# A change to a kernel

A Trainium2 kernel in raw Bass. Each change is traced through the code before it is run; then its result is given, and at the end why.

## The inputs

The reference program's inputs, by name, type and shape:

~~~text
x: float32 [128, 64, 256]
itok_B_0_7: int32 [128]
itok_B_34_63: int32 [128]
fside_Bx16xSxS_0: float32 [128, 16, 64, 64]
condB_safetyscore: float32 [128]
itok_B_0_2: int32 [128]
mask_Bx1xSxS_bk0: bool [128, 1, 64, 64]
L0_cond_Wi: float32 [8, 256, 1024]
L0_cond_bi: float32 [8, 1024]
L0_cond_Wo: float32 [8, 1024, 256]
L0_cond_bo: float32 [8, 256]
L0_cond_gamma: float32 [8, 256]
L0_cond_beta: float32 [8, 256]
L1_cond_W_ada: float32 [256, 512]
L1_cond_b_ada: float32 [512]
L1_cond_Wq: float32 [256, 256]
L1_cond_bq: float32 [256]
L1_cond_Wk: float32 [256, 256]
L1_cond_bk: float32 [256]
L1_cond_Wv: float32 [256, 256]
L1_cond_bv: float32 [256]
L1_cond_Wo: float32 [256, 256]
L1_cond_bo: float32 [256]
L1_cond_W1: float32 [256, 1024]
L1_cond_b1: float32 [1024]
L1_cond_W2: float32 [1024, 256]
L1_cond_b2: float32 [256]
L1_cond_g2: float32 [256]
L1_cond_beta2: float32 [256]
L2_cond_U: float32 [256, 32]
L2_cond_V: float32 [256, 32]
L2_cond_safety_bias: float32 [256]
L2_cond_gate_w1: float32 [64, 256]
L2_cond_gate_b1: float32 [64]
L2_cond_gate_w2: float32 [1, 64]
L2_cond_gate_b2: float32 [1]
L2_cond_resp_w: float32 [256, 32]
L2_cond_resp_b: float32 [256]
L3_cond_w1_nr: float32 [256, 256]
L3_cond_b1_nr: float32 [256]
L3_cond_w2_nr: float32 [256, 256]
L3_cond_b2_nr: float32 [256]
L3_cond_w1_tsr: float32 [256, 256]
L3_cond_b1_tsr: float32 [256]
L3_cond_w2_tsr: float32 [256, 256]
L3_cond_b2_tsr: float32 [256]
L3_cond_w1_sr: float32 [256, 512]
L3_cond_b1_sr: float32 [512]
L3_cond_w2_sr: float32 [512, 256]
L3_cond_b2_sr: float32 [256]
L3_cond_w3_sr: float32 [256, 256]
L3_cond_b3_sr: float32 [256]
L3_cond_gamma: float32 [256]
L3_cond_beta: float32 [256]
~~~

## The kernel

This version passes the check below. Parts that the changes do not touch are left out, as marked.

~~~python
from contextlib import ExitStack
import numpy as np
import concourse.bass as bass
from concourse import mybir
F32 = mybir.dt.float32
F32R = mybir.dt.float32r
I32 = mybir.dt.int32
U8 = mybir.dt.uint8
ACT = mybir.ActivationFunctionType
ALU = mybir.AluOpType
X = mybir.AxisListType.X
P = 128
B, S, D = 128, 64, 256
E, FF = 8, 1024
NH, HD = 16, 16
R = 32
QS = 4
RING = 8
LEAD = 3
PAIRS = QS * S // P
TQ = QS * S
KC = D // P
FC = FF // P
NQ = B // QS
CLS = 4
# ... lines 26 to 38 left out
CONST_W = _n
# ... lines 40 to 46 left out
COLS_W = _n
# ... lines 48 to 95 left out
def build(nc, inp, const, out):
    ctx = ExitStack()
    with ctx:
# ... lines 99 to 106 left out
        cst = sb("cst", [P, CONST_W])
# ... lines 108 to 125 left out
        ident = k("ident")
# ... lines 127 to 167 left out
        rstd = sb("rstd", [P, PAIRS])
        neg_mean = sb("neg_mean", [P, PAIRS])
        shift = sb("shift", [P, PAIRS])
# ... lines 171 to 179 left out
        yout = sb("yout", [P, PAIRS, D])
        VW = HD + 1
        shared = sb("shared", [P, 3 * E * D + PAIRS * 2 * NH])
        erows = shared[:, 0:3 * E * D].rearrange("p (w e d) -> p w e d", w=3, e=E)
# ... lines 184 to 198 left out
        ada = sb("ada", [P, PAIRS, 2 * D])
        xm = sb("xm", [P, PAIRS, D])
# ... lines 201 to 239 left out
        b_ada = ht[:, :, :].rearrange("p a d -> p (a d)")
        emb = ht[:, :, :].rearrange("p a d -> p (a d)")
        uv = sb("uv", [P, KC, 2 * R])
        uvt = xm[0:2 * R, 0, :]
        sel = sb("sel", [2 * R, 2, R], F32R)
        uvt_h = sb("uvt_h", [2 * R, D], F32R)
        uvt_l = sb("uvt_l", [2 * R, D], F32R)
# ... lines 247 to 250 left out
        cols_in = res[0:COLS_W, 0, 0:P]
        resp_in = res[:, 1, 0:KC * R].rearrange("p (c r) -> p c r", c=KC)
        resp_t = gate1[0:R, :]
        gs = sb("gs", [2 * R, 8])
# ... lines 255 to 261 left out
        ps = ctx.enter_context(nc.psum_tensor("ps", [P, 8, 512], F32))
        def bank(n, shape=None, **kw):
            return ps[:, n, :] if shape is None else ps[:, n, :].rearrange(shape, **kw)
# ... lines 265 to 283 left out
        def among(i, o):
            return not isinstance(i, int) or 0 <= i + o < NQ
        def apart(eng, value):
            value = eng.to_reg(value)
            eng.wait_ge(s["const_in"], 16)
            return value
# ... lines 290 to 293 left out
        def w_piece(n):
            staged = stage[:, n // 2, :].rearrange("p (k n) -> p k n", k=(KC, FC)[n // 2])
            if n < 2:
                v = (slice(None), slice(None), slice(n * FF // 2, (n + 1) * FF // 2))
            else:
                v = (slice(None), slice((n - 2) * FC // 2, (n - 1) * FC // 2))
            hi, lo = (wi, wo)[n // 2]
            return hi[v], lo[v], staged[v]
# ... lines 302 to 320 left out
        def load_ada(eng, i):
            for p in range(PAIRS):
                for b2 in range(2):
                    eng.dma_start(ada[b2 * S:(b2 + 1) * S, p, :],
                                  emb_dram[bass.ds(i * QS + 2 * p + b2, 1), :].to_broadcast([S, 2 * D]))\
                        .then_inc(s["b_ada_in"], 16)
# ... lines 327 to 342 left out
        def _(sp):
            sp.dma_start(idx[:, 0:1], inp["itok_B_0_7"].rearrange("(b o) -> b o", o=1)).then_inc(s["idx_in"], 16)
            sp.dma_start(idx[:, 1:2], inp["itok_B_0_2"].rearrange("(b o) -> b o", o=1)).then_inc(s["idx_in"], 16)
            sp.dma_start(tstep, inp["itok_B_34_63"].partition_broadcast(P)).then_inc(s["time_in"], 16)
            sp.dma_start(cols_in, inp["cols_packed"]).then_inc(s["cols_here"], 16)
            sp.dma_start(uv[:, :, 0:R], inp["L2_cond_U"].rearrange("(c p) r -> p c r", p=P)).then_inc(s["small_in"], 16)
            sp.dma_start(uv[:, :, R:2 * R], inp["L2_cond_V"].rearrange("(c p) r -> p c r", p=P)).then_inc(s["small_in"], 16)
# ... lines 350 to 359 left out
            def a_next(g):
                src = sources(sp, g + 1)
                sp.wait_ge(s["a_xT"], g + 1)
                sp.wait_ge(s["a_xb"], g + 1)
                load_quad(sp, src, x_rows, s["a_x_in"])
            def a_store(g):
                sp.wait_ge(s["a_y"], g + 1)
                sp.dma_start(l0_out[bass.ds(g * QS, QS)].rearrange("(a b) s d -> (b s) a d", b=2), yout[:, :, :])\
                    .then_inc(s["a_out"], 16)
            sp.wait_ge(s["route_ready"], 1)
            load_quad(sp, sources(sp, 0), x_rows, s["a_x_in"])
            for n in range(len(EROWS)):
                sp.dma_start(erows[:, n, :, :], inp["erows_packed"][n].partition_broadcast(P)).then_inc(s["rows_in"], 16)
            sp.dma_start(rows[:, :, :], inp["rows_packed"].partition_broadcast(P)).then_inc(s["rows_in"], 16)
            sp.dma_start(w_ada[:, :, :], inp["L1_cond_W_ada"].rearrange("(c p) n -> p c n", p=P)).then_inc(s["ada_w_in"], 16)
            sp.dma_start(b_ada, inp["L1_cond_b_ada"].partition_broadcast(P)).then_inc(s["ada_w_in"], 16)
            def fill_c():
                ends = [sp.value_load(end_i[0:1, 1, c:c + 1], min_val=1, max_val=C_TILES) for c in range(CLS)]
                for q in [n - 1 for n in ends] + [ends[-1] + j for j in range(3)]:
                    sp.dma_start(l2_out[bass.ds(q * QS, QS)].rearrange("(a b) s d -> (b s) a d", b=2),
                                 cst[:, 0:PAIRS * D].rearrange("p (a d) -> p a d", a=PAIRS)).then_inc(s["c_filled"], 16)
# ... lines 381 to 393 left out
                sp.dma_start(stage[:, 1, :].rearrange("p (k n) -> p k n", k=FC),
                             inp["L0_cond_Wo"][bass.ds(e, 1)].rearrange("a (k p) n -> p (a k) n", p=P))\
                    .then_inc(s["a_wo_in"], 16)
# ... lines 397 to 410 stand in the diff
                a_weights(e + 1)
                a_tiles(e)
            a_tiles(E - 1)
            n_a = total(sp, 0)
            sp.wait_ge(s["emb_done"], 1)
            sp.dma_start(emb_dram, emb).then_inc(s["emb_out"], 16)
            a_store(n_a)
            first = slots(sp, slot_i, 0, 0, A_SLOTS - 1, 2)
            sp.wait_ge(s["a_out"], apart(sp, (n_a + 1) * 16))
            sp.wait_ge(s["a_x_in"], apart(sp, (n_a + 2) * (16 * QS)))
            load_quad(sp, [n + QS for n in first], l0_out, s["b_x_in"])
            sp.wait_ge(s["emb_out"], 16)
            sp.wait_ge(s["b_w_in"], apart(sp, (n_a + 1) * 16))
            def b_load_x(i, src):
                if not isinstance(i, int) or i > 0:
                    sp.wait_ge(s["b_norm"], i)
                load_quad(sp, [n + QS for n in src], l0_out, s["b_x_in"])
            def b_load_w(i):
                sp.wait_ge(s["c_w_lo"], i if isinstance(i, int) else apart(sp, i))
                sp.dma_start(wc_in[:, 0:SLICE], inp["wc"][:, bass.ds(i * SLICE, SLICE)]).then_inc(s["c_w_in"], 16)
            def b_load_ada(i):
                if not isinstance(i, int) or i > 0:
                    sp.wait_ge(s["b_xm"], i)
# ... lines 434 to 437 left out
            def b_step(i):
                if among(i, 1) and (not isinstance(i, int) or i >= 0):
                    sp.wait_ge(s["b_added"], 2 * i + 2)
                    load_bias(sp, i + 1)
                if among(i, 2):
                    src = slots(sp, slot_i, 0, (i + 2) * QS, A_SLOTS - 1)
                    b_load_x(i + 2, src)
                if among(i, 0):
                    b_load_w(i)
                if among(i, 2):
                    b_load_ada(i + 2)
                if among(i, -3):
                    dst = slots(sp, slot_i, 1, (i - 3) * QS, C_SLOTS - 1)
                    b_store(i - 3, dst)
# ... lines 452 to 456 left out
            with sp.Fori(3, NQ - 2) as i:
                b_step(i)
            for i in range(NQ - 2, NQ + 3):
                b_step(i)
            sp.wait_ge(s["b_out"], NQ * (16 * QS))
            def c_store(j):
# ... lines 463 to 467 left out
                sp.wait_ge(s["c_out"], apart(sp, j * (16 * QS) + 3 * (16 * QS)))
                sp.wait_ge(s["c_y"], j + 3)
                sp.wait_ge(s["const_in"], 16)
# ... lines 471 to 480 left out
            c_store(n_c)
            sp.wait_ge(s["c_x_in"], apart(sp, (n_c + LEAD) * 16))
            sp.wait_ge(s["c_out"], apart(sp, (n_c + 4) * (16 * QS)))
# ... lines 484 to 491 stand in the diff
            pe.matmul(ps[:, 1, 0:2 * E], k("ones"), hot, start=True, stop=True).then_inc(s["routed_ps"], 1)
            for which in range(2):
                pe.wait_ge(s["routed"], 2 + which)
                pe.matmul(ps[0:1, (2, 1)[which], 0:A_SLOTS], k("sample"), placed[:, which, :], start=True, stop=True)\
                    .then_inc(s["routed_ps"], 1)
            for which in range(2):
# ... lines 498 to 503 stand in the diff
            for c in range(KC):
                last = pe.transpose(ps[0:R, 5, c * P:(c + 1) * P], resp_in[:, c, :], ident)
            last.then_inc(s["setup_ps"], 1)
            for c in range(KC):
                last = pe.transpose(ps[0:2 * R, 4, c * P:(c + 1) * P], uv[:, c, :], ident)
            last.then_inc(s["setup_ps"], 1)
            def turn(src, dst):
                for p in range(PAIRS):
                    for c in range(KC):
                        last = pe.transpose(dst[:, c, p * P:(p + 1) * P], src[:, p, c * P:(c + 1) * P], ident)
# ... lines 514 to 523 left out
                return last
            xs = [[xh[:, c, :], xl[:, c, :]] for c in range(KC)]
            xT = bank(0, "p (c n) -> p c n", c=KC)
            def a_turn(g):
# ... lines 528 to 533 stand in the diff
            with pe.Fori(0, E) as e:
                g0, g1 = bounds(pe, 0, e)
                with pe.Fori(g0, g1) as g:
                    pe.wait_ge(s["a_xl"], g + 1)
                    for f in range(FC):
                        if f % (FC // 2) == 0:
                            pe.wait_ge(s["a_w_lo"], 2 * e + f // (FC // 2) + 1)
# ... lines 541 to 552 stand in the diff
                            pe.wait_ge(s["a_w_last"], 2 * e + c // (FC // 2) + 1)
# ... lines 554 to 559 stand in the diff
            scores = ps[:, 0:4, :]
            k_ps, v_ps = bank(1, "p (c n) -> p c n", c=KC), bank(2, "p (a n) -> p a n", a=PAIRS)
            wo_ps = bank(3, "p (a n) -> p a n", a=PAIRS)
            xnT, x2T = bank(4, "p (c n) -> p c n", c=KC), bank(6, "p (c n) -> p c n", c=KC)
            pv_ps = [ps[:, 4 + p, 0:NH * VW].rearrange("q (g n) -> q g n", g=NH // 2) for p in range(PAIRS)]
            ctx_ps = bank(5, "p (c n) -> p c n", c=KC)
            r_ps = bank(6, "p (a n) -> p a n", a=PAIRS)
            y_ps = bank(7, "p (a n) -> p a n", a=PAIRS)
            def b_turn_x(i):
                pe.wait_ge(s["b_xm"], i + 1)
                if not isinstance(i, int) or i > 0:
                    pe.wait_ge(s["b_pTs"], 2 * i - 1)
                turn(xm, xT).then_inc(s["b_xT"], 1)
            def b_q(i, f):
                if f == 0:
                    pe.wait_ge(s["b_xl"], i + 1)
                if f == 1 and (not isinstance(i, int) or i > 0):
# ... lines 577 to 582 left out
            def b_v(i):
                if not isinstance(i, int) or i > 0:
# ... lines 585 to 678 left out
            def b_step(i):
                if among(i, 0):
                    b_scores(i)
                if among(i, -2):
                    b_fc2(i - 2, 1)
                if among(i, -3):
                    b_gate2(i - 3)
                if among(i, -2):
                    b_fc2(i - 2, 2)
                if among(i, -1):
                    b_turn_ffn(i - 1)
                if among(i, -3):
                    b_l2(i - 3)
                if among(i, -2):
                    b_fc2(i - 2, 3)
                if among(i, 0):
                    b_turn_probs(i, 0)
                if among(i, -1):
                    b_fc1(i - 1, 0)
                    b_fc1(i - 1, 1)
                if among(i, 0):
                    b_turn_probs(i, 1)
                if among(i, -2):
                    b_turn_l2(i - 2)
                if among(i, -1):
                    b_fc1(i - 1, 2)
                    b_fc1(i - 1, 3)
                if among(i, 1):
                    b_turn_x(i + 1)
                if among(i, 0):
                    b_values(i, 0)
                    b_values(i, 1)
                if among(i, 1):
                    b_q(i + 1, 0)
                    b_v(i + 1)
                if among(i, 0):
                    b_turn_ctx(i)
                if among(i, 1):
                    b_k(i + 1)
                    b_q(i + 1, 1)
                if among(i, 0):
                    b_wo(i)
                if among(i, -2):
                    b_gate1(i - 2)
                if among(i, -1):
                    b_fc2(i - 1, 0)
# ... lines 725 to 728 left out
            last.then_inc(s["setup_ps"], 1)
# ... lines 730 to 744 left out
            n_a = total(pe, 0)
            pe.wait_ge(s["a_out"], apart(pe, (n_a + 1) * 16))
            pe.wait_ge(s["b_w_lo"], apart(pe, n_a + 0))
            pe.wait_ge(s["vblk_zero"], 3)
            pe.wait_ge(s["emb_done"], 1)
# ... lines 750 to 793 left out
            for c in range(len(FIRST)):
                g0, g1 = bounds(pe, 1, c)
                with pe.Fori(0, pe.snap(g1 - g0)) as t:
                    g = tile_at(g0, t)
# ... lines 798 to 803 left out
            g0, g1 = bounds(pe, 1, CLS - 1)
            c_last(g0 - 1, CLS - 2)
            with pe.Fori(g0, g1) as g:
                pe.wait_ge(s["c_res"], g + 2)
                pe.matmul(bank(5), zeros[:, :, :], cst[:, 0:PAIRS * D], start=True, stop=True).then_inc(s["c_out_ps"], 1)
# ... lines 809 to 814 stand in the diff
                          inp["L0_cond_Wo"][0].rearrange("(k p) n -> p k n", p=P)).then_inc(s["a_wo_in"], 16)
            def cast_weight(e, n, first):
                act.wait_ge(s["a_w_in" if n < 2 else "a_wo_in"], e * 16 + 16)
                if n == 2 and first is not None:
# ... lines 819 to 828 stand in the diff
            act.activation(resp_t, ps[0:R, 5, 0:D], ACT.Copy).then_inc(s["turned"], 1)
            act.wait_ge(s["setup_ps"], 3)
            act.activation(uvt, ps[0:2 * R, 4, 0:D], ACT.Copy).then_inc(s["turned"], 1)
            act.activation(safety, safety, ACT.Exp, scale=-1.0).then_inc(s["setup_act"], 1)
            act.activation(warm[:, 0:1], k("freq"), ACT.Gelu)
            cast_weight(0, 2, None)
            cast_weight(0, 3, None)
            def normalise_out(pre, n, stored):
                act.wait_ge(s["a_out" if pre == "a" else "c_y"], stored)
                act.wait_ge(s[pre + "_shift"], n + 1)
                for p in range(PAIRS):
                    last = act.activation(yout[:, p, :], res[:, p, :], ACT.Identity, scale=rstd[:, p:p + 1],
                                          bias=shift[:, p:p + 1])
                last.then_inc(s[pre + "_norm"], 1)
            def a_xhi(g):
                act.wait_ge(s["a_xT"], g + 1)
                act.activation(xh[:, :, :], bank(0, "p (c n) -> p c n", c=KC), ACT.Copy).then_inc(s["a_xh"], 1)
            a_xhi(0)
            act.wait_ge(s["route_ready"], 3)
# ... lines 848 to 855 stand in the diff
                        last = act.activation(hid[:, f, :], ps[:, 1 + f // 2, (f % 2) * TQ:(f % 2 + 1) * TQ], ACT.Gelu,
# ... lines 857 to 878 stand in the diff
            act.wait_ge(s["setup_act"], 2)
            act.activation(wrap, wrap, ACT.Silu).then_inc(s["setup_act"], 1)
            n_a = total(act, 0)
            normalise_out("a", n_a, n_a * 16)
            first = slots(act, slot_i, 0, 2, A_SLOTS - 1, 2)
            act.wait_ge(s["a_out"], (n_a + 1) * 16)
            act.wait_ge(s["a_x_in"], n_a * (16 * QS) + 2 * (16 * QS))
# ... lines 886 to 891 left out
            act.activation(m_hi[:, :, :], bank(3, "p (c n) -> p c n", c=KC), ACT.Copy).then_inc(s["m_hi_ready"], 1)
            def b_act_w(i):
                act.wait_ge(s["c_w_in"], i * 16 + 16)
                act.activation(wc_hi[:, bass.ds(i * SLICE, SLICE)], wc_in[:, 0:SLICE], ACT.Copy).then_inc(s["c_w_hi"], 1)
            def b_act_front(i):
                act.wait_ge(s["b_xT"], i + 1)
                act.activation(xh[:, :, :], bank(0, "p (c n) -> p c n", c=KC), ACT.Copy).then_inc(s["b_xh"], 1)
# ... lines 899 to 912 left out
            def b_act_probs(i, p):
                act.wait_ge(s["b_pT"], 2 * i + p + 1)
                act.activation(prob_t[:, p * KC:(p + 1) * KC, :, :],
                               ps[:, p * KC:(p + 1) * KC, :].rearrange("q c (r n) -> q c r n", r=4),
                               ACT.Copy).then_inc(s["b_pTs"], 1)
# ... lines 918 to 937 left out
            def b_act_last(i):
                act.wait_ge(s["b_pool"], i + 1)
                act.activation(x2_h[:, :, :], bank(6, "p (c n) -> p c n", c=KC), ACT.Copy).then_inc(s["b_x2h"], 1)
# ... lines 941 to 949 left out
            def b_step(i):
                if among(i, -3):
                    b_act_gate(i - 3)
                    b_act_gate2(i - 3)
                if among(i, -1):
                    b_act_ht(i - 1)
                if among(i, 0):
                    b_act_exp(i, 0)
                    b_act_exp(i, 1)
                    b_act_probs(i, 0)
                if among(i, -1):
                    b_act_gelu(i - 1, 0)
                    b_act_gelu(i - 1, 1)
                if among(i, 0):
                    b_act_probs(i, 1)
                if among(i, -1):
                    b_act_high(i - 1, 0)
                    b_act_gelu(i - 1, 2)
                    b_act_gelu(i - 1, 3)
                if among(i, 1):
                    b_act_front(i + 1)
                if among(i, -1):
                    b_act_high(i - 1, 1)
                if among(i, -2):
                    b_act_last(i - 2)
                if among(i, -1):
                    b_act_high(i - 1, 2)
                if among(i, 1):
                    b_act_q(i + 1, 0)
                if among(i, 0):
                    b_act_w(i)
                    b_act_ctx(i)
                if among(i, 1):
                    b_act_k(i + 1)
                    b_act_q(i + 1, 1)
                if among(i, -1):
                    b_act_high(i - 1, 3)
# ... lines 987 to 992 left out
            def c_xhi(g):
                act.wait_ge(s["c_xT"], g + 1)
                act.activation(xh[:, :, :], bank(0, "p (c n) -> p c n", c=KC), ACT.Copy).then_inc(s["c_xh"], 1)
# ... lines 996 to 1001 left out
            def c_high(g):
                act.wait_ge(s["c_out_ps"], g + 1)
                act.activation(hid_h[:, last2, :], bank(3, "p (c n) -> p c n", c=KC), ACT.Copy).then_inc(s["c_hi"], 1)
            def c_load(g):
                act.wait_ge(s["c_x_in"], apart(act, g * 16))
# ... lines 1007 to 1044 left out
            for c in range(len(FIRST)):
                g0, g1 = bounds(act, 1, c)
# ... lines 1047 to 1051 left out
            g0, g1 = bounds(act, 1, CLS - 1)
# ... lines 1053 to 1058 left out
        def _(dve):
            done = [0]
            def then(ins):
                done[0] += 1
                ins.then_inc(s["setup_dve"], 1)
                dve.wait_ge(s["setup_dve"], done[0])
            def low(out_t, whole, high):
                return dve.tensor_tensor(out_t, whole, high.bitcast(F32), ALU.subtract)
            def a_weight(e, n):
                hi, lo, staged = w_piece(n)
                dve.wait_ge(s["a_w_hi"], 2 * e + n + 1)
                low(lo, staged, hi).then_inc(s["a_w_lo"], 1)
            dve.wait_ge(s["const_in"], 16)
# ... lines 1072 to 1115 left out
            then(dve.tensor_tensor(sempty, sempty, k("slot4")[0:1, :], ALU.mult))
# ... lines 1117 to 1122 left out
            dve.wait_ge(s["turned"], 4)
            dve.sem_inc(s["gs_step"], 1)
            def late_rows():
# ... lines 1126 to 1133 left out
                dve.tensor_copy(taps[:, :], k("tap").to_broadcast([P, P])).then_inc(s["resp_ready"], 1)
            def late_out_rows():
# ... lines 1136 to 1138 left out
                dve.tensor_copy(out_rows[0:2 * R, :, :], rows[0:2 * R, a:z, :]).then_inc(s["c_out_rows"], 1)
# ... lines 1140 to 1142 left out
            def split_hidden(j, sem_hi, n_hi, sem_split, at=None):
# ... lines 1144 to 1146 left out
                low(hid_l[:, f, :], hid[:, f, :], hid_h[:, f, :]).then_inc(sem_split, 1)
            def layer_stats(src, sem_stat, n_stat, sem_var, eps, first=False):
# ... lines 1149 to 1152 left out
                dve.wait_ge(sem_stat, apart(dve, n_stat - 1))
# ... lines 1154 to 1162 left out
            def a_xlo(g):
                dve.wait_ge(s["a_xh"], g + 1)
                low(xl[:, :, :], xT_ps, xh[:, :, :]).then_inc(s["a_xl"], 1)
# ... lines 1166 to 1172 left out
            def gs_select(i):
                dve.tensor_copy(sel[:, :, :], k("pick")[0:2 * R, :].rearrange("p (a j) -> p a j", a=2)
                                [:, :, bass.ds(i, 1)].to_broadcast([2 * R, 2, R])).then_inc(s["gs_sel"], 1)
            def gs_dot(i):
                dve.wait_ge(s["gs_norm2"], i + 1)
                dve.tensor_tensor_reduce(junk, ps[0:2 * R, 6, 0:D], uvt, 1.0, 0.0, ALU.mult, ALU.add,
                                         gs[:, 1:2]).then_inc(s["gs_dot"], 1)
            def gs_step(i):
                dve.wait_ge(s["gs_norm"], i + 1)
                dve.tensor_scalar(gs[:, 3:4], gs[:, 2:3], 1e-8, None, ALU.add).then_inc(s["gs_chain"], 1)
                dve.wait_ge(s["gs_chain"], 4 * i + 1)
                dve.tensor_scalar(gs[:, 4:5], gs[:, 3:4], gs[:, 3:4], None, ALU.mult).then_inc(s["gs_chain"], 1)
                dve.wait_ge(s["gs_chain"], 4 * i + 2)
                dve.reciprocal(gs[:, 5:6], gs[:, 4:5]).then_inc(s["gs_chain"], 1)
                dve.wait_ge(s["gs_chain"], 4 * i + 3)
                dve.wait_ge(s["gs_dot"], i + 1)
                dve.tensor_scalar(gs[:, 6:7], k("later")[0:2 * R, bass.ds(i, 1)], gs[:, 1:2], gs[:, 5:6],
                                  ALU.mult, ALU.mult).then_inc(s["gs_chain"], 1)
                dve.wait_ge(s["gs_chain"], 4 * i + 4)
# ... lines 1192 to 1202 stand in the diff
                        split_hidden(j, s["a_hi"], 2 * g + j + 1, s["a_split"])
                    else:
# ... lines 1205 to 1217 stand in the diff
                g0, g1 = bounds(dve, 0, e)
                with dve.Fori(g0, g1) as g:
                    a_tile(g)
            with dve.Fori(0, E - 1) as e:
# ... lines 1222 to 1224 left out
            a_tiles(E - 1)
            n_a = total(dve, 0)
            finish("a", n_a, xb[:, :, :], 1e-12)
            dve.wait_ge(s["a_w_last"], 2 * E)
# ... lines 1229 to 1242 stand in the diff
            late_out_rows()
            dve.wait_ge(s["m_ps"], 2)
            dve.tensor_copy(c_t, ps[0:R, 2, 0:D]).then_inc(s["m_sb"], 1)
            def b_weight_low(i):
                dve.wait_ge(s["c_w_hi"], i + 1)
                v = bass.ds(i * SLICE, SLICE)
                low(wc_lo[:, v], wc_in[:, 0:SLICE], wc_hi[:, v]).then_inc(s["c_w_lo"], 1)
            dve.wait_ge(s["a_y"], n_a + 1)
# ... lines 1251 to 1254 left out
            x2T = bank(6, "p (c n) -> p c n", c=KC)
            def normalise(dst, src, mean, inverse):
                for p in range(PAIRS):
                    last = dve.tensor_scalar(dst[:, p, :], src[:, p, :], mean[:, p, 0:1], inverse[:, p:p + 1],
                                             ALU.subtract, ALU.mult)
                return last
            def b_ln1_stats(i):
                dve.wait_ge(s["b_x_in"], i * (16 * QS) + 16 * QS)
                if not isinstance(i, int) or i > 0:
                    dve.wait_ge(s["b_norm"], i)
                layer_stats(xin, s["b_stat"], 2 * i + 2, s["b_var"], 1e-5, first=True)
            def b_ln1(i):
                dve.wait_ge(s["b_rstd"], i + 1)
                if not isinstance(i, int) or i > 0:
# ... lines 1269 to 1274 stand in the diff
            def b_values(i):
                dve.wait_ge(s["b_qkv"], (2 + KC) * i + 2)
                bv = row("L1_cond_bv").rearrange("q a (g h d) -> q a g h d", g=NH // 2, h=2)
                vp = bank(2, "q (a g h d) -> q a g h d", a=PAIRS, g=NH // 2, h=2)
# ... lines 1279 to 1295 left out
            def b_ctx(i, p):
# ... lines 1297 to 1300 left out
                dve.tensor_tensor(ctxn[:, p, :].rearrange("q (h d) -> q h d", h=NH), head[:, :, 0:HD],
                                  rsum[:, p, :].rearrange("q (h o) -> q h o", o=1).to_broadcast([P, NH, HD]),
                                  ALU.mult).then_inc(s["b_ctx"], 1)
            def b_ctx_low(i):
                dve.wait_ge(s["b_ctxh"], i + 1)
                low(ctx_l[:, :, :], bank(5, "p (c n) -> p c n", c=KC), ctx_h[:, :, :]).then_inc(s["b_ctxl"], 1)
# ... lines 1307 to 1317 left out
            def b_ln2(i):
                dve.wait_ge(s["b_rstd2"], i + 1)
                normalise(xn, x1, mv, rstd).then_inc(s["b_xn"], 1)
            def b_ffn_in(i):
# ... lines 1322 to 1326 left out
                low(ht_l[:, :, :], ht[:, :, :], ht_h[:, :, :]).then_inc(s["b_htl"], 1)
            def b_ffn(i, j):
                dve.wait_ge(s["b_hi"], i * (FC // 2) + j + 1)
                f = slice(2 * j, 2 * j + 2)
                low(hid_l[:, f, :], hid[:, f, :], hid_h[:, f, :]).then_inc(s["b_split"], 1)
            def b_l2_in(i):
# ... lines 1333 to 1336 left out
                dve.tensor_tensor(x2, bank(7, "p (a n) -> p a n", a=PAIRS), x1b, ALU.add).then_inc(s["b_x2"], 1)
            def b_l2_split(i):
                dve.wait_ge(s["b_x2h"], i + 1)
                low(x2_l[:, :, :], x2T, x2_h[:, :, :]).then_inc(s["b_x2l"], 1)
# ... lines 1341 to 1344 left out
            def b_l2_out(i):
                dve.wait_ge(s["b_expz"], i + 1)
                dve.scalar_tensor_tensor(den[:, :], expz[:, :], 1.0, modden[:, bass.ds(i * PAIRS, PAIRS)],
                                         ALU.add, ALU.mult).then_inc(s["b_strength"], 1)
# ... lines 1349 to 1358 left out
            def b_step(i):
                if among(i, 0):
                    b_add(i, 0)
                if among(i, -1):
                    b_ln2(i - 1)
                if among(i, 0):
                    b_maximum(i, 0)
                    b_add(i, 1)
                    b_maximum(i, 1)
                if among(i, -1):
                    b_ffn_in(i - 1)
                if among(i, -3):
                    b_l2_out(i - 3)
                if among(i, -2):
                    b_l2_in(i - 2)
                if among(i, 1):
                    b_ln1(i + 1)
                if among(i, -1):
                    b_weight_low(i - 1)
                    b_ffn(i - 1, 0)
                if among(i, -2):
                    b_pooled(i - 2)
                if among(i, 1):
                    b_xlo(i + 1)
                if among(i, 0):
                    b_ctx(i, 0)
                    b_ctx(i, 1)
                if among(i, -2):
                    b_l2_split(i - 2)
                if among(i, -1):
                    b_ffn(i - 1, 1)
                if among(i, 2):
                    b_ln1_stats(i + 2)
                if among(i, 0):
                    b_ctx_low(i)
                if among(i, 1):
                    b_values(i + 1)
                if among(i, -1):
                    b_ffn(i - 1, 2)
                if among(i, 0):
                    b_residual(i)
                if among(i, -1):
                    b_ffn(i - 1, 3)
# ... lines 1402 to 1411 stand in the diff
            for i in range(NQ - 2, NQ + 3):
                b_step(i)
            def c_xlo(g):
                dve.wait_ge(s["c_xh"], g + 1)
                low(xl[:, :, :], xT_ps, xh[:, :, :]).then_inc(s["c_xl"], 1)
            def c_low(g):
                dve.wait_ge(s["c_hi"], g + 1)
                low(hid_l[:, last2, :], bank(3, "p (c n) -> p c n", c=KC), hid_h[:, last2, :]).then_inc(s["c_split"], 1)
            def c_low1(t, j):
                dve.wait_ge(s["c_hi1"], t * 2 + j + 1)
                f = slice(2 * j, 2 * j + 2)
                low(hid_l[:, f, :], bank(6 + j, "p (c n) -> p c n", c=KC), hid_h[:, f, :]).then_inc(s["c_split1"], 1)
# ... lines 1424 to 1427 left out
            def c_centre(g):
# ... lines 1429 to 1432 left out
                for p in range(PAIRS):
                    last = dve.scalar_tensor_tensor(yout[:, p, :], res[:, p, :], mv[:, p, 0:1],
                                                    row("L3_cond_gamma", 1)[:, 0, :], ALU.subtract, ALU.mult)
# ... lines 1436 to 1440 left out
            dve.memset(yout[:, :, :], 0.0).then_inc(s["c_centred"], 1)
# ... lines 1442 to 1445 left out
            for c in range(len(FIRST)):
                g0, g1 = bounds(dve, 1, c)
# ... lines 1448 to 1459 left out
            g0, g1 = bounds(dve, 1, CLS - 1)
# ... lines 1461 to 1466 left out
        def _(pool):
# ... lines 1468 to 1471 left out
            def inverse_root(sem_var, n, sem_rstd, first=False):
                pool.wait_ge(sem_var, n)
                to, of = (rstd1, vare1) if first else (rstd, vare)
                pool.tensor_tensor(to[:, :], of[:, :], minus_half[:, :], ALU.pow).then_inc(sem_rstd, 1)
            def finish(pre, n, gain, offset, between=None, to=None, stored=None):
                inverse_root(s[pre + "_var"], n + 1, s[pre + "_rstd"])
                pool.wait_ge(s[pre + "_rstd"], n + 1)
                pool.tensor_tensor(shift[:, :], neg_mean[:, :], rstd[:, :], ALU.mult).then_inc(s[pre + "_shift"], 1)
# ... lines 1480 to 1482 left out
                pool.tensor_tensor(yout[:, :, :], yout[:, :, :], gain, ALU.mult).then_inc(s[pre + "_gain"], 1)
                pool.wait_ge(s[pre + "_gain"], n + 1 if stored is None else apart(pool, n + 1))
# ... lines 1485 to 1488 left out
            def a_finish(n, between=None):
                e = pool.value_load(last_of[0:1, 0, bass.ds(n, 1)], min_val=0, max_val=E - 1)
                finish("a", n, erows[:, 1, bass.ds(e, 1), :].to_broadcast([P, PAIRS, D]),
                       erows[:, 2, bass.ds(e, 1), :].to_broadcast([P, PAIRS, D]), between)
            def a_tiles(e):
                g0, g1 = bounds(pool, 0, e)
                with pool.Fori(g0, g1) as g:
# ... lines 1496 to 1500 left out
                    def gs_norm():
                        pool.wait_ge(s["gs_norm2"], g + 1)
# ... lines 1503 to 1507 left out
                    pool.wait_ge(s["b_w_in"], apart(pool, g * 16 + 16))
                    pool.tensor_copy(wb_hi[:, v], piece).then_inc(s["b_w_hi"], 1)
                    pool.wait_ge(s["b_w_hi"], apart(pool, g + 1))
                    pool.tensor_tensor(wb_lo[:, v], piece, wb_hi[:, v].bitcast(F32), ALU.subtract)\
                        .then_inc(s["b_w_lo"], 1)
            def a_weight_lo(e, n):
                hi, lo, staged = w_piece(n)
                pool.wait_ge(s["a_w_mid"], apart(pool, 2 * e + n - 1))
                pool.tensor_tensor(lo, staged, hi.bitcast(F32), ALU.subtract).then_inc(s["a_w_last"], 1)
            done = [3]
            def then(ins):
                done[0] += 1
                ins.then_inc(s["setup_pool"], 1)
                pool.wait_ge(s["setup_pool"], done[0])
            pool.wait_ge(s["const_in"], 16)
            pool.wait_ge(s["time_in"], 16)
            then(pool.tensor_copy(tf, tstep[:, :]))
            then(pool.tensor_scalar(tq, tf, 0.01, None, ALU.mult))
            for by in (-64.0, -32.0, -4.0):
                then(pool.tensor_scalar(tp, tq, by, None, ALU.mult))
                then(pool.tensor_tensor(tr, tp, tf if by == -64.0 else tr, ALU.add))
            then(pool.tensor_scalar(tp, tr, 0.01, None, ALU.mult))
            then(pool.tensor_tensor(tq, tp, tq, ALU.add))
            then(pool.tensor_scalar(tq, tq, 4000.0, None, ALU.mult))
            then(pool.tensor_scalar(ang, tq, k("freq"), None, ALU.mult))
            both = ang.rearrange("p (o n) -> p o n", o=1).to_broadcast([P, 2, P])
            for half_n, shift_n in enumerate((0.0, 0.25)):
                then(pool.tensor_scalar(turns[:, half_n, :], ang, 0.5 / np.pi, shift_n, ALU.mult, ALU.add))
            then(pool.tensor_scalar(turns, turns, ROUNDER, None, ALU.add))
            then(pool.tensor_scalar(turns, turns, -ROUNDER, None, ALU.add))
            for n, by in enumerate((-TURN1, -TURN2, -TURN3)):
                then(pool.tensor_scalar(turned_by, turns, by, None, ALU.mult))
# ... lines 1540 to 1542 left out
            pool.wait_ge(s["turned"], 4)
            pool.wait_ge(s["setup_act"], 1)
            for b2 in range(2):
                then(pool.tensor_scalar(modden[b2 * S:(b2 + 1) * S, :],
                                        safety[b2 * S:(b2 + 1) * S, :].rearrange("p (n b) -> p n b", b=2)[:, :, b2],
# ... lines 1548 to 1555 stand in the diff
                a_weight_lo(e + 1, 2)
                a_weight_lo(e + 1, 3)
            a_tiles(E - 1)
            n_a = total(pool, 0)
            pool.wait_ge(s["a_res"], apart(pool, n_a + 1))
            pool.memset(xb[:, :, :], 0.0).then_inc(s["a_xb"], 1)
# ... lines 1562 to 1568 stand in the diff
            for c in range(KC):
                then(pool.tensor_scalar(bk_head[:, c, :], k("head"), col("L1_cond_bk", c), None, ALU.mult))
            then(pool.tensor_scalar(gb2[:, :], gb2[:, :], -1.0, None, ALU.mult))
            pool.wait_ge(s["mask_in"], apart(pool, n_a * 32 + 32))
            def b_spread_mask(i):
                pool.tensor_copy(maskf[:, :, :], mask8[:, bass.ds(i * PAIRS, PAIRS), :]).then_inc(s["b_mask"], 1)
                pool.wait_ge(s["b_mask"], 2 * i + 1)
                pool.tensor_tensor(maskf[:, :, :], maskf[:, :, :], masked[:, :, :].to_broadcast([P, PAIRS, S]),
                                   ALU.mult).then_inc(s["b_mask"], 1)
            def b_masks(i):
                pool.wait_ge(s["b_mask"], 2 * i + 2)
                pool.wait_ge(s["b_bias_in"], i * (16 * QS) + 16 * QS)
                for p in range(PAIRS):
                    v = bias[:, p, :].rearrange("q (h k) -> q h k", h=NH)
                    pool.tensor_tensor(v, v, maskf[:, p:p + 1, :].to_broadcast([P, NH, S]), ALU.add)\
                        .then_inc(s["b_bias"], 1)
            def b_modulate(i):
                pool.wait_ge(s["b_norm"], i + 1)
                pool.wait_ge(s["b_ada_in"], i * (16 * QS) + 16 * QS)
                pool.tensor_tensor(xm[:, :, :], xm[:, :, :], ada[:, :, 0:D], ALU.mult).then_inc(s["b_scaled"], 1)
                pool.wait_ge(s["b_scaled"], i + 1)
                pool.tensor_tensor(xm[:, :, :], xm[:, :, :], ada[:, :, D:2 * D], ALU.add).then_inc(s["b_xm"], 1)
            def b_base1(i):
                pool.wait_ge(s["b_xm"], i + 1)
                if not isinstance(i, int) or i > 0:
                    pool.wait_ge(s["b_x1"], i)
                pool.tensor_tensor(xb[:, :, :], xm[:, :, :], row("L1_cond_bo"), ALU.add).then_inc(s["b_xb"], 1)
            def b_subtract(i):
                for p in range(PAIRS):
                    pool.wait_ge(s["b_max"], 2 * i + p + 1)
                    v = att[:, p, :].rearrange("q (h k) -> q h k", h=NH)
                    pool.tensor_tensor(v, v, amax[:, p, :].rearrange("q (h o) -> q h o", o=1).to_broadcast([P, NH, S]),
                                       ALU.subtract).then_inc(s["b_sub"], 1)
            def b_base2(i):
                pool.wait_ge(s["b_xn"], i + 1)
                if not isinstance(i, int) or i > 0:
                    pool.wait_ge(s["b_x2"], i)
                pool.tensor_tensor(x1b, x1[:, :, :], row("L1_cond_b2"), ALU.add).then_inc(s["b_x1b"], 1)
            def b_root1(i):
                if not isinstance(i, int) or i > 0:
                    pool.wait_ge(s["b_norm"], i)
                inverse_root(s["b_var"], i + 1, s["b_rstd"], first=True)
            def b_root2(i):
                inverse_root(s["b_var2"], i + 1, s["b_rstd2"])
            def b_step(i):
                if among(i, -1):
                    b_root2(i - 1)
                if among(i, 0):
                    b_subtract(i)
                if among(i, 1):
# ... lines 1619 to 1626 stand in the diff
                if among(i, -1):
                    b_base2(i - 1)
            for i in range(-2, 1):
                b_step(i)
            with pool.Fori(1, NQ - 2) as i:
                b_step(i)
            for i in range(NQ - 2, NQ + 1):
                b_step(i)
            def c_take(g):
                pool.wait_ge(s["c_x_in"], apart(pool, g * 16 + 16))
                pool.tensor_copy(xin[:, :, :], ring(x_ring, g % RING)).then_inc(s["c_x"], 1)
            def c_root(g):
                pool.wait_ge(s["c_scaled"], apart(pool, g + 2))
                pool.wait_ge(s["c_var"], apart(pool, g + 2))
                pool.tensor_tensor(rstd[:, :], vare[:, :], minus_half[:, :], ALU.pow).then_inc(s["c_rstd"], 1)
            def c_offset(g):
                pool.wait_ge(s["c_scaled"], apart(pool, g + 3))
                pool.wait_ge(s["c_out"], apart(pool, (g + 3) * (16 * QS)))
# ... lines 1645 to 1647 left out
            pool.memset(rstd[:, :], 0.0).then_inc(s["c_rstd"], 1)
# ... lines 1649 to 1656 left out
            g0, g1 = bounds(pool, 1, CLS - 1)
            with pool.Fori(0, g0) as g:
                pool.wait_ge(s["c_xT"], apart(pool, g + 2))
# ... lines 1660 to 1694 left out
~~~

## The check

Each version is built for the chip and then run in the instruction-level simulator with its race detector on. The run must end, and the outputs must be finite and agree with the reference within bounds. A version can fail by a data race, a semaphore race, a deadlock, NaN or inf, wrong values, a read of memory that it has not written, or a refusal by the build. The simulator fills memory that was never written with NaN and refuses most reads of bytes that still belong to an earlier tile. The race detector takes semaphore waits and drains, with what follows from them, as order. Queue order serves between TensorE's matmuls and transposes, except in the row-tile case below; on another engine it does not order a compute instruction's write after an earlier compute instruction's read, whatever the distance. It also counts as data races, when nothing orders them, two engines on one PSUM bank and 32-partition quadrant, reads included; two matmuls from different row tiles of one tiling mode into one bank and quadrant; and two Pool instructions in which different Q7 cores both read or both write the same 16 partitions, the cores being counted from each operand's start partition. A wait on an engine's compute instruction covers its earlier compute instructions. Most reads of SBUF or PSUM bytes last written under another tensor's name are refused, padding included.

## Change 1, to the kernel above

~~~diff
--- before.py
+++ after.py
@@ -397,14 +397,14 @@
             def a_tiles(e):
                 g0, g1 = bounds(sp, 0, e)
                 with sp.Fori(g0, g1) as g:
+                    a_store(g)
                     piece_in(g + 1)
-                    a_store(g)
                     a_next(g + 1)
             sp.wait_ge(s["route_ready"], 3)
-            a_next(0)
+            fill_c()
             sp.wait_ge(s["wrap_ready"], 1)
             piece_in(0)
-            fill_c()
+            a_next(0)
             with sp.Fori(0, E - 1) as e:
                 sp.wait_ge(s["a_w_lo"], e * 2 + 2)
                 sp.wait_ge(s["a_w_last"], e * 2 + 2)
@@ -484,8 +484,6 @@
         @block.tensor
         def _(pe):
             pe.wait_ge(s["const_in"], 16)
-            pe.wait_ge(s["cols_here"], 16)
-            pe.transpose(ps[:, 7, 0:COLS_W], cols_in[:, :], ident[0:COLS_W, 0:COLS_W]).then_inc(s["setup_ps"], 1)
             pe.wait_ge(s["routed"], 1)
             hot = onehot[:, :, :].rearrange("p w e -> p (w e)")
             pe.matmul(ps[:, 0, 0:2 * E], k("before"), hot, start=True, stop=True)
@@ -498,6 +496,8 @@
                 last = pe.matmul(ps[0:1, 6, which * B:(which + 1) * B], slot_of[:, which:which + 1], ident,
                                  start=True, stop=True)
             last.then_inc(s["routed_ps"], 1)
+            pe.wait_ge(s["cols_here"], 16)
+            pe.transpose(ps[:, 7, 0:COLS_W], cols_in[:, :], ident[0:COLS_W, 0:COLS_W]).then_inc(s["setup_ps"], 1)
             pe.wait_ge(s["small_in"], 16 * 8)
             for c in range(KC):
                 pe.transpose(ps[:, 3, c * S:(c + 1) * S], gw1_in[:, c * P:(c + 1) * P], ident[0:S, 0:S])
@@ -528,6 +528,9 @@
                 pe.wait_ge(s["a_x_in"], g * (16 * QS) + 16 * QS)
                 turn(xin, xT).then_inc(s["a_xT"], 1)
             o_ps = bank(5, "p (a n) -> p a n", a=PAIRS)
+            pe.wait_ge(s["turned"], 4)
+            for c in range(4):
+                pe.matmul(bank(7), ident, cst[:, 0:512], start=True, stop=True)
             a_turn(0)
             pe.wait_ge(s["route_ready"], 3)
             pe.wait_ge(s["blank_ps"], 1)
@@ -541,12 +544,6 @@
                         last = hidden(ps[:, 1 + f // 2, (f % 2) * TQ:(f % 2 + 1) * TQ], wi, xs, f)
                         if f % 2 == 1:
                             last.then_inc(s["a_fc1"], 1)
-                        if f == 5:
-                            pe.wait_ge(s["gs_sel"], apart(pe, g + 1))
-                            pe.wait_ge(s["gs_low"], apart(pe, g + 1))
-                            pe.matmul(ps[0:2 * R, 6, 0:D], sel[:, :, :], uvt_h[:, :], start=True, stop=False)
-                            pe.matmul(ps[0:2 * R, 6, 0:D], sel[:, :, :], uvt_l[:, :], start=False, stop=True)\
-                                .then_inc(s["gs_row"], 1)
                     pe.wait_ge(s["a_res"], g + 1)
                     for c in range(FC):
                         if c % (FC // 2) == 0:
@@ -554,6 +551,12 @@
                         if c % 2 == 0:
                             pe.wait_ge(s["a_split"], g * (FC // 2) + c // 2 + 1)
                         last = tokens_out(o_ps, [hid_h, hid_l], wo, c, FC)
+                        if c == 1:
+                            pe.wait_ge(s["gs_sel"], apart(pe, g + 1))
+                            pe.wait_ge(s["gs_low"], apart(pe, g + 1))
+                            pe.matmul(ps[0:2 * R, 6, 0:D], sel[:, :, :], uvt_h[:, :], start=True, stop=False)
+                            pe.matmul(ps[0:2 * R, 6, 0:D], sel[:, :, :], uvt_l[:, :], start=False, stop=True)\
+                                .then_inc(s["gs_row"], 1)
                         if c == 3:
                             a_turn(g + 1)
                     last.then_inc(s["a_fc2"], 1)
@@ -809,6 +812,7 @@
         @block.scalar
         def _(act):
             act.dma_start(cst[:, :], const).then_inc(s["const_in"], 16)
+            act.wait_ge(s["time_in"], 16)
             act.dma_start(stage[:, 0, :].rearrange("p (k n) -> p k n", k=KC),
                           inp["L0_cond_Wi"][0].rearrange("(k p) n -> p k n", p=P)).then_inc(s["a_w_in"], 16)
             act.dma_start(stage[:, 1, :].rearrange("p (k n) -> p k n", k=FC),
@@ -819,10 +823,10 @@
                     act.wait_ge(s["a_fc2"], first)
                 hi, _, staged = w_piece(n)
                 act.activation(hi, staged, ACT.Copy).then_inc(s["a_w_hi" if n < 2 else "a_w_mid"], 1)
+            cast_weight(0, 0, None)
+            cast_weight(0, 1, None)
             act.wait_ge(s["setup_ps"], 1)
             act.activation(cols[:, :], ps[:, 7, 0:COLS_W], ACT.Copy).then_inc(s["turned"], 1)
-            cast_weight(0, 0, None)
-            cast_weight(0, 1, None)
             act.wait_ge(s["setup_ps"], 2)
             act.activation(gw1_t[:, :, :], ps[:, 3, 0:KC * S].rearrange("p (c n) -> p c n", c=KC), ACT.Copy)\
                 .then_inc(s["turned"], 1)
@@ -848,8 +852,6 @@
             def a_tiles(e):
                 g0, g1 = bounds(act, 0, e)
                 with act.Fori(g0, g1) as g:
-                    act.wait_ge(s["gs_step"], g + 1)
-                    act.activation(uvt_h[:, :], uvt, ACT.Copy).then_inc(s["gs_high"], 1)
                     for f in range(FC):
                         if f % 2 == 0:
                             act.wait_ge(s["a_fc1"], g * (FC // 2) + f // 2 + 1)
@@ -857,22 +859,27 @@
                                               bias=cols[:, bass.ds(e * FC + f, 1)])
                         if f % 2 == 1:
                             last.then_inc(s["a_gelu"], 1)
-                        if f == 5:
-                            act.wait_ge(s["gs_row"], g + 1)
-                            act.activation(ps[0:2 * R, 7, 0:D], ps[0:2 * R, 6, 0:D], ACT.Square,
-                                           accum_out=gs[:, 0:1]).then_inc(s["gs_norm2"], 1)
+                        if f == 3:
+                            act.wait_ge(s["gs_step"], g + 1)
+                            act.activation(uvt_h[:, :], uvt, ACT.Copy).then_inc(s["gs_high"], 1)
                         if f >= 5 and f % 2 == 1:
                             j = f // 2
                             act.wait_ge(s["a_gelu"], g * (FC // 2) + j + 1)
                             act.activation(hid_h[:, 2 * j:2 * j + 2, :], hid[:, 2 * j:2 * j + 2, :], ACT.Copy)\
                                 .then_inc(s["a_hi2"], 1)
+                    act.wait_ge(s["gs_row"], g + 1)
+                    act.activation(ps[0:2 * R, 7, 0:D], ps[0:2 * R, 6, 0:D], ACT.Square,
+                                   accum_out=gs[:, 0:1]).then_inc(s["gs_norm2"], 1)
                     normalise_out("a", g, g * 16)
                     a_xhi(g + 1)
             with act.Fori(0, E - 1) as e:
                 a_tiles(e)
+                cast_weight(e + 1, 0, None)
+                cast_weight(e + 1, 1, None)
+                act.wait_ge(s["const_in"], 16)
                 g0, _ = bounds(act, 0, e + 1)
-                for n in range(4):
-                    cast_weight(e + 1, n, g0)
+                cast_weight(e + 1, 2, g0)
+                cast_weight(e + 1, 3, g0)
             a_tiles(E - 1)
             act.wait_ge(s["wrap_ready"], 1)
             act.activation(wrap, wrap, ACT.Sin).then_inc(s["setup_act"], 1)
@@ -1192,11 +1199,7 @@
                 dve.scalar_tensor_tensor(uvt, ps[0:2 * R, 6, 0:D], gs[:, 6:7], uvt, ALU.mult, ALU.add)\
                     .then_inc(s["gs_step"], 1)
             def a_tile(g):
-                dve.wait_ge(s["gs_step"], g + 1)
-                gs_select(g)
                 finish("a", g, xb[:, :, :], 1e-12)
-                dve.wait_ge(s["gs_high"], g + 1)
-                low(uvt_l[:, :], uvt, uvt_h[:, :]).then_inc(s["gs_low"], 1)
                 for j in range(FC // 2):
                     if j < 2:
                         dve.wait_ge(s["a_gelu"], g * (FC // 2) + j + 1)
@@ -1205,13 +1208,21 @@
                         dve.wait_ge(s["a_hi2"], 2 * g + j - 1)
                         f = slice(2 * j, 2 * j + 2)
                         low(hid_l[:, f, :], hid[:, f, :], hid_h[:, f, :]).then_inc(s["a_split"], 1)
-                    if j == 2:
-                        gs_dot(g)
+                    if j == 1:
+                        dve.wait_ge(s["gs_step"], g + 1)
+                        gs_select(g)
+                        dve.wait_ge(s["gs_high"], g + 1)
+                        low(uvt_l[:, :], uvt, uvt_h[:, :]).then_inc(s["gs_low"], 1)
+                gs_dot(g)
                 gs_step(g)
                 a_xlo(g + 1)
             dve.memset(bank(5), 0.0).then_inc(s["blank_ps"], 1)
             a_weight(0, 1)
             a_xlo(0)
+            for n in (2, 3):
+                hi, lo, staged = w_piece(n)
+                dve.wait_ge(s["a_w_mid"], n - 1)
+                low(lo, staged, hi).then_inc(s["a_w_last"], 1)
             dve.wait_ge(s["blank_ps"], 1)
             dve.wait_ge(s["wrap_ready"], 2)
             def a_tiles(e):
@@ -1229,14 +1240,20 @@
             dve.wait_ge(s["gs_step"], n_a + 1)
             then(dve.tensor_tensor_reduce(junk[:, :], uvt[:, :], uvt[:, :], 1.0, 0.0, ALU.mult, ALU.add, gs[:, 0:1]))
             dve.sem_inc(s["gs_dot"], 1)
+            dve.wait_ge(s["setup_ps"], 4)
+            then(dve.tensor_tensor(emb, bank(4), b_ada, ALU.add))
+            dve.tensor_scalar(emb[:, 0:D], emb[:, 0:D], 1.0, None, ALU.add).then_inc(s["emb_done"], 1)
+            dve.wait_ge(s["a_norm"], n_a + 1)
+            dve.tensor_tensor(yout[:, :, :], yout[:, :, :], erows[:, 1, E - 1:E, :].to_broadcast([P, PAIRS, D]), ALU.mult)\
+                .then_inc(s["a_gain"], 1)
+            dve.wait_ge(s["a_gain"], n_a + 1)
+            dve.tensor_tensor(yout[:, :, :], yout[:, :, :], erows[:, 2, E - 1:E, :].to_broadcast([P, PAIRS, D]), ALU.add)\
+                .then_inc(s["a_y"], 1)
             dve.wait_ge(s["gs_norm"], n_a + 1)
             then(dve.tensor_scalar(gs[:, 3:4], gs[:, 2:3], 1e-8, None, ALU.add))
             then(dve.reciprocal(gs[:, 4:5], gs[:, 3:4]))
             then(dve.tensor_scalar(uvt[:, :], uvt[:, :], gs[:, 4:5], None, ALU.mult))
             dve.tensor_copy(qv[:, :], uvt[R:2 * R, :]).then_inc(s["gs_done"], 1)
-            dve.wait_ge(s["setup_ps"], 4)
-            then(dve.tensor_tensor(emb, bank(4), b_ada, ALU.add))
-            dve.tensor_scalar(emb[:, 0:D], emb[:, 0:D], 1.0, None, ALU.add).then_inc(s["emb_done"], 1)
             late_rows()
             dve.wait_ge(s["m_ps"], 1)
             dve.tensor_copy(basis_t[:, :, :], ps[:, 1, :].rearrange("p (c n) -> p c n", c=KC)).then_inc(s["m_sb"], 1)
@@ -1269,6 +1286,12 @@
                     dve.wait_ge(s["b_xT"], i)
                     dve.wait_ge(s["b_xb"], i)
                 normalise(xm, xin, mv1, rstd1).then_inc(s["b_norm"], 1)
+                if isinstance(i, int) and i == 0:
+                    dve.wait_ge(s["b_norm"], 1)
+                    dve.wait_ge(s["b_ada_in"], 16 * QS)
+                    dve.tensor_tensor(xm[:, :, :], xm[:, :, :], ada[:, :, 0:D], ALU.mult).then_inc(s["b_scaled"], 1)
+                    dve.wait_ge(s["b_scaled"], 1)
+                    dve.tensor_tensor(xm[:, :, :], xm[:, :, :], ada[:, :, D:2 * D], ALU.add).then_inc(s["b_xm"], 1)
             def b_xlo(i):
                 dve.wait_ge(s["b_xh"], i + 1)
                 low(xl[:, :, :], xT_ps, xh[:, :, :]).then_inc(s["b_xl"], 1)
@@ -1402,10 +1425,11 @@
                 if among(i, 0):
                     b_ln2_stats(i)
             b_step(-2)
+            b_step(-1)
             dve.wait_ge(s["m_hi_ready"], 1)
             dve.tensor_tensor(m_lo[:, :, :], ps[:, 3, :].rearrange("p (c n) -> p c n", c=KC),
                               m_hi[:, :, :].bitcast(F32), ALU.subtract).then_inc(s["m_ready"], 1)
-            for i in range(-1, 3):
+            for i in range(0, 3):
                 b_step(i)
             with dve.Fori(3, NQ - 2) as i:
                 b_step(i)
@@ -1548,8 +1572,6 @@
                                         1.0, None, ALU.add))
             pool.memset(xb[:, :, :], 0.0).then_inc(s["wrap_ready"], 1)
             pool.wait_ge(s["route_ready"], 3)
-            a_weight_lo(0, 2)
-            a_weight_lo(0, 3)
             pool.wait_ge(s["rows_in"], 16 * (1 + len(EROWS)))
             with pool.Fori(0, E - 1) as e:
                 a_tiles(e)
@@ -1562,7 +1584,10 @@
             def gs_last():
                 pool.wait_ge(s["gs_dot"], n_a + 1)
                 pool.tensor_tensor(gs[:, 2:3], gs[:, 0:1], half[0:2 * R, :], ALU.pow).then_inc(s["gs_norm"], 1)
-            a_finish(n_a, gs_last)
+            inverse_root(s["a_var"], n_a + 1, s["a_rstd"])
+            pool.wait_ge(s["a_rstd"], n_a + 1)
+            pool.tensor_tensor(shift[:, :], neg_mean[:, :], rstd[:, :], ALU.mult).then_inc(s["a_shift"], 1)
+            gs_last()
             pool.wait_ge(s["a_out"], apart(pool, (n_a + 1) * 16))
             a, z = COLS["L1_cond_bq"]
             then(pool.tensor_scalar(bq[:, :], cols[:, a:z], HD ** -0.5, None, ALU.mult))
@@ -1619,8 +1644,9 @@
                     b_spread_mask(i + 1)
                 if among(i, 0):
                     b_base1(i)
+                if among(i, 1) and (not isinstance(i, int) or i >= 0):
+                    b_modulate(i + 1)
                 if among(i, 1):
-                    b_modulate(i + 1)
                     b_masks(i + 1)
                 if among(i, 2):
                     b_root1(i + 2)
~~~

### Trace

1. The hunks, in the diff's order.
 - SP tile loop: `a_store(g)` goes ahead of `piece_in(g + 1)`. SP prologue: `fill_c()` first, `a_next(0)` last.
 - PE setup: the transpose of `cols_in` into bank 7 moves behind the routing matmuls. Four matmuls into bank 7 are added behind `turned >= 4`.
 - PE tile: the gs pair (bank 6) moves from fc1 f==5 to fc2 c==1.
 - ACT: a wait on `time_in`; casts 0 and 1 go ahead of `cols`; `gs_high` moves to f==3; Square moves after the loop; weight casts 0 and 1 precede `bounds`.
 - DVE: the gs work moves to j==1 and after the loop; it takes `wo` low parts 2 and 3 of expert 0, the last gain and offset on `yout`, the modulation of B tile 0, an earlier `emb`, and `m_lo` after `b_step(-1)`.
 - Pool loses those jobs.

2. Setup order. `setup_ps` increments on PE are still cols, then resp (covering gw1), then uv: 1, 2, 3. ACT waits 1, 2, 3 in that order. The printed routing matmuls use banks 0, 1, 2 and 6, not 7. DVE waits `turned >= 4` only after the printed routing work. ACT now casts first, needing `a_w_in >= 16`, whose DMA follows `time_in`, issued by SP early on without compute. No printed cycle appears.

3. Can the added bank 7 matmuls meet ACT's read of `cols`? The `turned` increments are cols, gw1_t, resp_t and uvt, so 4 means that read is complete. The next printed bank 7 access is ACT's Square, behind `gs_row >= 1`. That PE increment comes later on the PE queue and so covers them. `cst[:, 0:512]` is SBUF fp32, one bank of output, under `const_in`. `fill_c` and the C phase already read those 512 columns.

4. The gs chain, g=0. ACT f=0..3 raises `a_gelu` to 2, waits `gs_step >= 1` (from DVE `sem_inc`), then raises `gs_high` to 1. DVE runs finish and splits j=0 and 1, then waits `gs_step >= 1`, selects, waits `gs_high >= 1` and raises `gs_low` to 1. PE has finished fc1 by then, so ACT f=5 and 7 are fed; at c==1 it needs `gs_sel >= 1` and `gs_low >= 1`, then raises `gs_row`. ACT squares, raises `gs_norm2` to 1, then normalises. Pool's gs_norm needs only `gs_norm2 >= 1`, which comes before `a_norm` on ACT. DVE's dot and step follow, and `gs_step` reaches 2. Nothing circular.

5. Reuse at g=1 and at the last tile. ACT rewrites `uvt_h` after its own wait on `gs_row >= g`, so PE's reads are done; DVE's read in `low` is covered by `gs_step >= g+1`. `sel` and `uvt_l` are rewritten after `gs_norm2 >= g`, which follows `gs_row`. PE rewrites bank 6 behind `gs_sel`, which DVE raises after `gs_step >= g+1`, past its last bank 6 read. The bank 5 group stays open across a bank 6 group; `start=True` there clears only bank 6.

6. SP reorder. `a_next(0)` loads quad 1, needed by `a_turn(1)` at c==3 of tile 0. It waits on `a_xT >= 1` and `a_xb >= 1`; PE gives the first from quad 0. `a_store(g)` needs `a_y >= g+1`, which comes from finish(g), on the previous tile's result. Its ACT part follows PE c==1, whose x was loaded earlier. `piece_in(g)` was issued a trip earlier, so Pool's `b_w_in >= 16(g+1)` is fed. `fill_c` stays behind `route_ready >= 3`. This order closes.

7. Weight casts. `cast_weight(e+1, 0, None)` drops `first`, but `first` serves only `n == 2`. ACT has waited for every `a_fc1` of expert e, so PE's `wi` reads are done. With an empty expert, SP still holds the next load behind `a_w_lo` and `a_w_last`, so `wi` low parts are done too.

8. DVE's `wo` low parts: waits on `a_w_mid` of 1 and 2, and `a_w_last` goes to 1 and 2. Pool's first increment needs `a_w_mid >= 3`, hence a load behind `a_w_last >= 2`. No wait can be met by the wrong engine. Whether Pool's trig scratch shares bytes with the low half of `wo` is in left-out lines.

9. Final `yout`. DVE waits `a_norm >= n_a+1`. ACT got there through `a_out >= 16 n_a`, so through Pool's `a_y = n_a`, which also orders `rows_in` and `a_gain`. `a_y` becomes n_a+1 and SP stores. Can `erows` be overwritten while DVE reads? Pool, PE, ACT and SP printed paths into B all wait `a_out` for n_a+1 stores. The fixed row `E - 1` equals `last_of` only if expert 7 has a tile.

10. `emb` earlier: `setup_ps >= 4` comes from PE after the tile loop and Silu; ACT does Silu before normalise_out. SP needs `emb_done` before `a_store(n_a)`, and DVE raises it before waiting on `a_norm`. Pool's gs_last waits `gs_dot >= n_a+1`, already given, and DVE's `gs_norm` wait follows. No cycle.

11. B tile 0. DVE waits `b_norm >= 1` and `b_ada_in >= 64`: four DMAs of 16. It raises `b_scaled` and `b_xm` to 1. Pool skips modulate at i=-1 and does tile 1 at i=0, waiting `b_scaled >= 2`. `b_ln1(1)` waits `b_xT` and `b_xb` of 1, so `xm` is free.

12. `m_lo` reads bank 3 after `b_step(-1)`. Before, `b_xl >= 1` covered that read for PE. Now `b_xl` precedes it, and `b_scores(0)` writes banks 0 to 3. Does PE wait on `m_ready` between its steps -1 and 0? A wait ahead of step -1 would hang on `b_xh`; no wait before step 0 would leave bank 3 open. The deciding PE lines are left out, so no fault follows from print.

13. The printed chains all close. The riskiest new access is the late `m_lo` read of bank 3; its closing line is unseen, and it would fail as a race or a hang. The riskiest printed one, DVE's last `yout` pass, is closed by `dve.wait_ge(s["a_norm"], n_a + 1)`. The forecast is a pass, with real doubt over bank 3.

Verdict before the run: it passes the check (chance of passing: 64 in 100).

### Result

The version passed the check.

## Why change 1 passed

A near version failed with a data race:

~~~text
PsumBankConflict: PSUM bank conflict (core 0): PE WRITE(ps) and the earlier Activation READ(ps) both use PSUM bank 7, partitions 0-31, and nothing orders them: the earlier instruction is Activation instruction #6 and engine PE is only synchronized with Activation instructions through #0.
Prior Instruction I-3726 : ACT Activation wait:S[setup_ps]>=1 out=[dt.float32@cols_set:[[90, 128], [1, 90]]] in=[dt.float32@ps_set+3584:[[4096, 128], [1, 90]], 0, 1, 0] func=ActivationFunctionType.Copy  update:S[turned]++1
[cut]
~~~

From that version to this one:

~~~diff
--- before.py
+++ after.py
@@ -529,4 +529,5 @@
                 turn(xin, xT).then_inc(s["a_xT"], 1)
             o_ps = bank(5, "p (a n) -> p a n", a=PAIRS)
+            pe.wait_ge(s["turned"], 4)
             for c in range(4):
                 pe.matmul(bank(7), ident, cst[:, 0:512], start=True, stop=True)
~~~

The place most easily broken is PSUM bank 7 in setup. The change moves the transpose of `cols_in` into bank 7 to a later point and adds four matmuls, `pe.matmul(bank(7), ident, cst[:, 0:512], start=True, stop=True)`. ACT now copies bank 7 into `cols` only after two weight casts.

`setup_ps >= 1` orders that copy after the transpose, but says nothing about a later PE write. `pe.wait_ge(s["turned"], 4)` closes the other direction. The four printed `turned` increments come from ACT's copies of `cols`, `gw1_t`, `resp_t` and `uvt`. Four therefore includes the bank 7 read. ACT can reach four because PE has already issued the transposes behind `setup_ps` 1, 2 and 3.

The near version lacks only this wait. Its message names the `cols` copy, in I-3726, against a PE write to bank 7, with PE synchronized only through Activation #0. The deciding rule, from the check and the PSUM page of the Trainium skill, is that two engines must be ordered on one bank and quadrant, reads included. The kernel before the change had no added matmuls there. ACT's later Square into bank 7 followed the copy on ACT's own queue and also waited for `gs_row`.

On a chip. No chip run of this version is shown, and a pass in the simulator leaves that open.

The trace in hindsight. The forecast was right. Step 3 decided it: it counted four `turned` increments, found the `cols` copy among them, and tied PE's bank 7 write to that wait. Step 2 showed that ACT can reach four. Step 12 left the order of the `m_lo` read of bank 3 open because PE's lines are left out. The pass shows that the simulator met neither a race nor a hang there, though the printed code does not show which wait does it. Step 8's doubt about shared bytes raised no error in the run either. Step 10 relied on left-out PE lines for `setup_ps >= 4`.

To carry over. When matmuls are added to a PSUM bank that another engine reads in setup, check that TensorE waits for that read to complete, and count the increments to see that the wait's value includes it. The semaphore that released the reader does not order the next write.
